# A change to a kernel

A Trainium2 kernel in raw Bass. Each change is traced through the code before it is run; then its result is given, and at the end why.

## The inputs

From the reference program:

~~~python
kernel_name = 'mk_gnn_preln_d2_gnn_r8_4c0f3e'
~~~

The reference program's inputs, by name, type and shape:

~~~text
x: float32 [12500, 160]
src: int32 [212500]
dst: int32 [212500]
edge_attr_16: float32 [212500, 16]
edge_attr_3: float32 [212500, 3]
edge_attr_4: float32 [212500, 4]
edge_attr_64: float32 [212500, 64]
node_vec1: float32 [12500, 1]
L0_gnn_Wfc1: float32 [16, 64]
L0_gnn_Wfc2: float32 [64, 192]
L0_gnn_Wsc0: float32 [64, 64]
L0_gnn_Wsc1: float32 [32, 32]
L0_gnn_Wl1_0: float32 [64, 64]
L0_gnn_Wl1_1: float32 [32, 32]
L0_gnn_Wl2_s: float32 [96, 64]
L0_gnn_Wl2_v: float32 [96, 32]
L0_gnn_Wa: float32 [96, 1]
L1_gnn_W_skip0: float32 [64, 96]
L1_gnn_W_skip1: float32 [32, 32]
L1_gnn_W_nl0: float32 [64, 64]
L1_gnn_W_nl1: float32 [32, 32]
L1_gnn_W_fc1: float32 [64, 64]
L1_gnn_W_fc2: float32 [64, 224]
L1_gnn_W_out_s: float32 [96, 96]
L1_gnn_W_out_v: float32 [128, 32]
~~~

## The kernel

This version passes the check below. Parts that the changes do not touch are left out, as marked.

~~~python
from contextlib import ExitStack
import numpy as np
import concourse.bass as bass
from concourse import mybir
F32 = mybir.dt.float32
BF16 = mybir.dt.bfloat16
I32 = mybir.dt.int32
ALU = mybir.AluOpType
ACT = mybir.ActivationFunctionType
AX = mybir.AxisListType
P = 128
N_NODES = 12500
N_EDGES = 212500
NBLK = -(-N_NODES // P)
SPARE = NBLK
N_PAD = NBLK * P
N_TAB = (NBLK + 1) * P
CHUNK_TILES = 8
CHUNK = CHUNK_TILES * P
NCHUNK = -(-N_EDGES // CHUNK)
E_PAD = NCHUNK * CHUNK
NCOL = NCHUNK * CHUNK_TILES
# ... lines 23 to 28 left out
ST_TILES = 2
# ... lines 30 to 40 left out
NST = N_EDGES // ST + NBLK
# ... lines 42 to 46 left out
MID = NCHUNK - NCHUNK0
MID_STEPS = 2 * MID
BLOCK_LAG = 5
# ... lines 50 to 55 stand in the diff
assert TURN % GROUP == 0 and NST % GROUP == 0 and HELD % GROUP == 0
assert PER_TURN % 2 == 0 and MID % 2 == 0 and NBLK + BLOCK_LAG <= MID_STEPS + 2 and NCHUNK % SLOTS == 0
assert NHI * NLO >= NBIN and NCOL % PIECE == 0
assert E_PAD - N_EDGES >= ST and NST <= 1024 and NST % 2 == 0 and N_TAB > N_PAD
# ... lines 60 to 75 left out
L0.out_cols = 161
L0.kchunks = [128] * 4
L0.hot_bufs, L0.prod_bufs, L0.res_bufs, L0.add_lag = 4, 4, 3, 4
L0.accs, L0.stores, L0.store_lag = 6, 2, 6
L1 = Layer()
L1.n = 1
L1.fc_in, L1.wnum, L1.nsh, L1.meta = 64, 224, 3, 5
L1.w_cols = ((0, 224),)
L1.w_scale = ((0, 64, 1 / DENOM), (64, 128, SQRT3 / DENOM), (128, 192, 1 / DENOM), (192, 224, SQRT3 * 2.0 ** -0.5 / DENOM))
L1.skip_cols = (96, 96)
L1.agg = 640
L1.pw = 448
L1.pieces_at = 0
L1.hot0 = (288, 160)
# ... lines 90 to 97 stand in the diff
    _l.sh_at, _l.key_at, _l.idx_at, _l.width = _l.wnum, _l.wnum + 3, _l.wnum + 4, _l.wnum + 5
def turns(eng, steps, slots, body, tail=0, upto=None):
    assert steps % slots == 0
    end = steps // slots if upto is None else upto
    for it in range(2):
# ... lines 103 to 107 left out
    for step in range(end * slots, steps + tail):
# ... lines 109 to 111 left out
def build(nc, t, out):
    est = ExitStack()
    g = Shared()
    with est:
        def sb(name, shape, dt, ctx=est):
            return ctx.enter_context(nc.sbuf_tensor(name, shape, dt))
        def sem(name, ctx=est):
            return ctx.enter_context(nc.semaphore(name))
        def dram(name, shape, dt):
            return nc.dram_tensor(name, shape, dt, kind="Internal").ap()
        g.ps = [est.enter_context(nc.psum_tensor(f"bank{i}", [P, 512], F32)) for i in range(2)]
        g.ps2 = [est.enter_context(nc.psum_tensor(f"pair{i}", [P, 2, 512], F32)) for i in range(3)]
        g.sorted_rows = [dram(f"sorted_rows{l.n}", (E_PAD, l.width), I32) for l in (L0, L1)]
        g.feat_tab = [dram(f"feat_tab{l.n}", (N_PAD, D), F32) for l in (L0, L1)]
        g.agg_tab = [dram(f"agg_tab{l.n}", (N_TAB, l.agg), F32) for l in (L0, L1)]
        g.skip_tab = dram("skip_tab", (N_PAD, sum(L1.skip_cols)), F32)
# ... lines 128 to 131 left out
        g.ones_f = sb("ones_f", [P, P], F32)
        g.lower_bf = sb("lower_bf", [P, P], BF16)
        g.upper_bf = sb("upper_bf", [P, P], BF16)
        g.iota_bin = sb("iota_bin", [P, NBIN], BF16)
# ... lines 136 to 143 left out
        g.w_out = [sb(f"w_out{l.n}", [P, len(l.kchunks), l.out_cols], F32) for l in (L0, L1)]
# ... lines 145 to 151 left out
        g.count_c = [sb(f"count_c{n}", [NHI * NLO, 1], F32) for n in range(2)]
        g.bin_start = [sb(f"bin_start{n}", [1, NBIN], F32) for n in range(2)]
        g.hi1 = sb("hi1", [P, NCOL + CHUNK_TILES], BF16)
# ... lines 155 to 177 left out
def weight_loads(t, g):
    placed = []
    def rows_into(l, row, src, col):
        n, done = src.shape[0], 0
        while done < n:
            r = row + done
            k = min(n - done, P - r % P)
            placed.append((g.w_out[l.n][r % P:r % P + k, r // P, col:col + src.shape[1]], src[done:done + k, :]))
            done += k
    rows_into(L0, 96, t["L0_gnn_Wl2_s"][0:64, :], 0)
    rows_into(L0, 96, t["L0_gnn_Wa"][0:64, :], 160)
    for m in range(3):
        rows_into(L0, 32 * m, t["L0_gnn_Wl2_v"][64:96, :], 64 + 32 * m)
# ... lines 191 to 201 stand in the diff
                rows_into(L1, row, t["L1_gnn_W_out_s"][64:96, :], 0)
            else:
                i = 3 - j - k
                plus = (i, j, k) in ((0, 1, 2), (1, 2, 0), (2, 0, 1))
                rows_into(L1, row, t["L1_gnn_W_out_v"][96:128, :] if plus else g.neg_cross[:, :], 96 + 32 * i)
# ... lines 207 to 211 left out
    for l, name1, name2 in ((L0, "L0_gnn_Wfc1", "L0_gnn_Wfc2"), (L1, "L1_gnn_W_fc1", "L1_gnn_W_fc2")):
        for h in range(2):
            fc.append((g.w1[l.n][h * l.fc_in:(h + 1) * l.fc_in, 64 * h:64 * h + 64], t[name1]))
            col = 0
            for a, b in l.w_cols:
                fc.append((g.w2[l.n][64 * h:64 * h + 64, col:col + b - a], t[name2][:, a:b]))
                col += b - a
# ... lines 219 to 221 left out
def wide(a, n, w):
    return a.rearrange("p (o b) -> p o b", o=1).to_broadcast([P, n, w])
def tall(a, n, w):
    return a.rearrange("p (k o) -> p k o", o=1).to_broadcast([P, n, w])
def rank_buffers(l, sb, sem, g, bank, hi, place, group=HALF, c0=0, iota=None):
    r = Shared()
    r.l, r.bank, r.hi, r.place, r.group, r.c0 = l, bank, hi, place, group, c0
    r.iota = g.iota_bin[:, :] if iota is None else iota
    r.hot = [sb(f"bin_hot{s}", [P, CHUNK_TILES, NBIN], BF16) for s in range(2)]
    r.count = [sb(f"bin_count{s}", [P, NBIN], BF16) for s in range(2)]
    r.prod = sb("bin_prod", [P, CHUNK_TILES, NBIN], F32)
    r.red = sb("bin_red", [P, CHUNK_TILES], F32)
    r.same = sb("same", [P, group * CHUNK_TILES, CHUNK_TILES], BF16)
    r.below = sb("below", [P, group * CHUNK_TILES, CHUNK_TILES], BF16)
    r.inpart = sb("inpart", [P, group * CHUNK_TILES], F32)
# ... lines 237 to 244 left out
def bin_one_hot(dve, r, g, c, s, free):
    if free is not None:
        dve.wait_ge(r.prod_ready, free)
    dve.tensor_tensor(r.hot[s][:, :, :], wide(r.iota, CHUNK_TILES, NBIN),
                      tall(r.hi[:, bass.ds((c + r.c0) * CHUNK_TILES, CHUNK_TILES)], CHUNK_TILES, NBIN),
                      ALU.is_equal).then_inc(r.hot_made, 1)
# ... lines 251 to 264 left out
def rank_reduce(dve, r, c, again):
# ... lines 266 to 268 left out
    dve.tensor_reduce(r.red[:, :], r.prod[:, :, :], AX.X, ALU.add).then_inc(r.ranked, 1)
# ... lines 270 to 276 left out
def same_in_partition(dve, r, c):
    cols = lambda a: a.rearrange("p (c k) -> p c k", c=r.group)
    group = r.hi[:, bass.ds((c + r.c0) * CHUNK_TILES, r.group * CHUNK_TILES)]
    dve.tensor_tensor(
# ... lines 281 to 283 left out
        ALU.is_equal).then_inc(r.same_ready, 1)
# ... lines 285 to 291 left out
def count_in_partition(dve, r, it, again):
    dve.wait_ge(r.same_ready, it * 3 + 2)
    if again:
        dve.wait_ge(r.ranked, it * 2 * r.group)
    dve.tensor_reduce(r.inpart[:, :], r.below[:, :, :], AX.X, ALU.add).then_inc(r.same_ready, 1)
    dve.wait_ge(r.same_ready, it * 3 + 3)
def offsets_from_start(pe, r, g, first=True):
    return pe.matmul(r.bank[:, 0:NBIN], g.ones_f[0:1, :], g.bin_start[r.l.n][:, :], start=first, stop=False,
                     skip_group_check=True)
# ... lines 301 to 304 left out
def table_buffers(g, l, sb, sem, scratch=None):
# ... lines 306 to 318 left out
def tables_dve(dve, x, g):
# ... lines 320 to 345 left out
    then(dve.tensor_tensor(g.same_block[:, 1:NST], x.blk[:, 1:NST], x.blk[:, 0:NST - 1], ALU.is_equal))
# ... lines 347 to 349 left out
def tables_pe(pe, x, g):
    pe.wait_ge(x.tab, 6)
    pe.matmul(g.ps2[0][0:NBLK, 0, 0:1], g.upto_f[0:NBLK, 0:NBLK], x.tiles_c[:, :], start=True,
              stop=True).then_inc(x.tab_mm, 1)
    pe.wait_ge(x.tab, 8)
    for k, w in enumerate((g.ones_f[0:NBLK, :], x.count_w[:, :], x.tiles_w[:, :])):
        for h in range(2):
            last = pe.matmul(g.ps2[k][:, h, 0:HST], w, x.done[0:NBLK, h * HST:(h + 1) * HST], start=True, stop=True)
    last.then_inc(x.tab_mm, 1)
    pe.wait_ge(x.tab, 11)
def weight_tile(pe, l, g, out, hT, k):
    h = slice(64 * (k // HALF), 64 * (k // HALF) + 64)
    return pe.matmul(out, hT[h, k % HALF * P:(k % HALF + 1) * P], g.w2[l.n][h, :], start=True, stop=True)
def sort_edges(nc, t, g):
    with ExitStack() as ctx:
        def sb(name, shape, dt):
            return ctx.enter_context(nc.sbuf_tensor(f"{name}_e", shape, dt))
# ... lines 367 to 370 left out
        (s_zero, s_const, s_in, s_fc, s_w, s_wz, s_neg, s_scaled, digit, piece_hot, piece_used, bin_step, start_mm, masks,
         turned_here0, turned_here1, meta_here0, meta_here1, hid_ready, hT_ready, w_ready, evicted, copied) = (
            sem(x) for x in (
                "s_zero", "s_const", "s_in", "s_fc", "s_w", "s_wz", "s_neg", "s_scaled", "digit", "piece_hot", "piece_used",
# ... lines 375 to 380 left out
            sem(x) for x in ("stat", "root_ready", "h_ready", "t_ready", "nT_ready", "mm_ready", "feat_ready"))
        stored = [sem(f"stored{s}") for s in range(2)]
        scratch = sb("scratch", [P, 4 * NCOL], I32)
# ... lines 384 to 389 stand in the diff
        hot_lo = [sb(f"hot_lo{s}", [P, PIECE, NLO], BF16) for s in range(2)]
        mask_k = sb("mask_k", [NHI * NLO, CHUNK_TILES], F32)
        mask_h = sb("mask_h", [NHI * NLO, NHI], F32)
        own = sb("own", [NHI * NLO, CHUNK_TILES * NLO], F32)
        by_lo = sb("by_lo", [NHI * NLO, NLO], F32)
        spread = sb("spread", [NHI * NLO, NHI, NLO], F32)
# ... lines 396 to 410 left out
        r = rank_buffers(L0, sb, sem, g, g.ps[0], hi0, place, iota=g.ps[0][:, P:P + NBIN])
        iota_made = sem("iota_made")
        x = table_buffers(g, L0, sb, sem, scratch[:, :].bitcast(F32))
        fc, plain, placed = weight_loads(t, g)
# ... lines 415 to 422 stand in the diff
        ns, nv = S0 + L0.skip_cols[0], V0 + L0.skip_cols[1]
        block = ctx.enter_context(nc.Block())
        def behind(fn):
            def run_(step, it, s):
                if step is not None and not 0 <= step - 1 < NCHUNK:
# ... lines 428 to 443 left out
        def _(sp):
            for n, name in enumerate(("dst", "src")):
                sp.dma_start(keys[n], t[name]).then_inc(s_key[n], 16)
            sp.wait_ge(s_wz, 2)
            for dst, src in fc:
                sp.dma_start(dst, src).then_inc(s_fc, 16)
            sp.dma_start(attr[:, :], t["node_vec1"]).then_inc(s_in, 16)
            sp.dma_start(g.x_sb[:, :, :], t["x"].rearrange("p (n d) -> p n d", d=D)).then_inc(s_in, 16)
            for dst, src in plain:
                sp.dma_start(dst, src).then_inc(s_w, 16)
            sp.dma_start(g.neg_cross[:, :], t["L1_gnn_W_out_v"][96:128, :]).then_inc(s_neg, 16)
            sp.wait_ge(s_wz, 6)
            sp.wait_ge(s_neg, 17)
            for dst, src in placed:
                sp.dma_start(dst, src).then_inc(s_w, 16)
            def chunk(step, it, s):
                c = it * SLOTS + s
                if step is None or step < NCHUNK:
# ... lines 462 to 467 left out
                    sp.dma_start(meta[s % 2][:, :, :],
                                 lanes(t["meta0"][bass.ds(c * P, P), :], SMALL_LANES)).then_inc(meta_here[s % 2], 16)
                b = nodes(2)(step, it, s)
                if b is not None:
                    _, b, q, use = b
                    sp.wait_ge(feat_ready, b + 1)
                    sp.dma_start(g.feat_tab[0][bass.ds(b * P, P), :], feat[q][:, :]).then_inc(stored[q], 16)
            turns(sp, NCHUNK, SLOTS, chunk, upto=NODE_TURNS)
# ... lines 476 to 478 left out
        def _(pool):
# ... lines 480 to 483 left out
            for m in (g.ones_f, g.lower_bf, g.upper_bf):
# ... lines 485 to 487 left out
            pool.memset(g.hi1[:, NCOL:], 0.0).then_inc(s_zero, 1)
            for m in g.w_out:
# ... lines 490 to 493 left out
            pool.iota(g.iota_bin[:, :], [[1, NBIN]], base=0, channel_multiplier=0,
# ... lines 495 to 504 left out
                               base=0, pattern=[[-1, P]], channel_multiplier=1).then_inc(s_const, 1)
            pool.affine_select(out=g.tri[:, :, :], in_=g.tri[:, :, :], compare_op=ALU.is_gt, fill=0.0,
                               base=0, pattern=[[1, CHUNK_TILES], [-1, CHUNK_TILES]],
# ... lines 508 to 514 stand in the diff
                c = it * SLOTS + s
                pool.wait_ge(copied, c + 1)
                pool.wait_ge(evicted, c * 4 + 4)
                pool.wait_ge(r.place_here, c + 1)
                settle(pool, g.passed)
                for k in range(CHUNK_TILES):
                    pool.indirect_dma_start(
                        out=g.sorted_rows[0], out_offset=bass.IndirectOffsetOnAxis(ap=place[s][:, k:k + 1], axis=0),
                        in_=rows[s][:, k, :], in_offset=None).then_inc(rows_sent[s], 16)
            turns(pool, NCHUNK, SLOTS, scatter)
            for s in range(SLOTS):
                pool.wait_ge(rows_sent[s], CHUNK_TILES * 16 * (NCHUNK // SLOTS))
        @block.scalar
        def _(act):
# ... lines 529 to 536 left out
            def evict(step, it, s):
# ... lines 538 to 540 left out
                for n, i in enumerate(PAIRS):
# ... lines 542 to 552 left out
            def step_(step, it, s):
# ... lines 554 to 560 left out
                if step is None or step < NCHUNK:
# ... lines 562 to 564 left out
            turns(act, NCHUNK, SLOTS, step_, tail=1, upto=NODE_TURNS)
        @block.vector
        def _(dve):
            def digits(n):
                d = DIGITS * n
# ... lines 570 to 576 stand in the diff
                        dve.tensor_scalar(whole, keys[n], shift, None, ALU.logical_shift_right).then_inc(digit, 1)
                    else:
                        dve.tensor_scalar(whole, keys[n], 7, NLO - 1, ALU.logical_shift_right,
                                          ALU.bitwise_and).then_inc(digit, 1)
# ... lines 581 to 599 stand in the diff
                                  .to_broadcast([q, CHUNK_TILES, NLO]), ALU.mult).then_inc(bin_step, 1)
                dve.wait_ge(bin_step, 5 * n + 1)
                dve.tensor_reduce(by_lo[:, :], own[:, :].rearrange("p (k l) -> p l k", l=NLO), AX.X,
                                  ALU.add).then_inc(bin_step, 1)
                dve.wait_ge(bin_step, 5 * n + 2)
                dve.tensor_tensor(spread[:, :, :],
                                  by_lo[:, :].rearrange("p (o l) -> p o l", o=1).to_broadcast([q, NHI, NLO]),
                                  mask_h[:, :].rearrange("p (h o) -> p h o", o=1).to_broadcast([q, NHI, NLO]),
                                  ALU.mult).then_inc(bin_step, 1)
                dve.wait_ge(start_mm, 2 * n + 1)
                dve.tensor_copy(g.count_c[n][:, :], small[n][0:q, 0:1]).then_inc(bin_step, 1)
                dve.wait_ge(start_mm, 2 * n + 2)
                dve.tensor_copy(g.bin_start[n][:, :], small[n][0:1, 8:8 + NBIN]).then_inc(bin_step, 1)
            q = NHI * NLO
            dve.wait_ge(s_const, 8)
            dve.tensor_reduce(mask_k[:, :], g.ident[0:q, 0:q].rearrange("p (k h) -> p k h", h=NHI), AX.X,
                              ALU.add).then_inc(masks, 1)
# ... lines 617 to 628 stand in the diff
                    dve.tensor_scalar(g.w2[l.n][:, a:b], g.w2[l.n][:, a:b], c, None, ALU.mult).then_inc(s_scaled, 1)
            dve.wait_ge(s_in, 32)
            for k, c in enumerate((64.0 ** -0.5, 32.0 ** -0.5, 96.0 ** -0.5)):
# ... lines 632 to 643 left out
            def node_stats(st, b, q, use):
                xb = g.x_sb[:, bass.ds(b, 1), :].rearrange("p o d -> p (o d)")
# ... lines 646 to 671 left out
            def node_finish(st, b, q, use):
# ... lines 673 to 680 left out
                xs = g.x_sb[:, bass.ds(b, 1), 0:S0].rearrange("p o d -> p (o d)")
                xv = g.x_sb[:, bass.ds(b, 1), S0:D].rearrange("p o (v m) -> p (o m) v", m=3)
# ... lines 683 to 685 left out
            def step_(step, it, s):
# ... lines 687 to 690 left out
                if step is None or step < NCHUNK:
# ... lines 692 to 701 left out
                if step is None or step < NCHUNK:
# ... lines 703 to 709 left out
                if b is not None:
                    node_finish(*b)
                if s == 0 and (step is None or step < NCHUNK):
# ... lines 713 to 745 stand in the diff
            def hidden(step, it, s):
                c = it * SLOTS + s
                pe.wait_ge(turned_here[s % 2], 16 * (it * 2 + s // 2 + 1))
# ... lines 749 to 751 left out
            def weights(step, it, s):
                c = it * SLOTS + s
                pe.wait_ge(hT_ready, c + 1)
                for n in (0, 2):
                    if step is None or step >= 1:
                        pe.wait_ge(evicted, c * 4 + n - 2)
                    for k in range(2):
                        for i in PAIRS[n:n + 2]:
                            mm = weight_tile(pe, L0, g, w_bank[i][:, k * L0.wnum:(k + 1) * L0.wnum], hT[s % 2], 2 * i + k)
                    mm.then_inc(w_ready, 2)
# ... lines 762 to 777 left out
            def step_(step, it, s):
# ... lines 779 to 781 left out
                    tables_pe(pe, x, g)
                if step is None or step < NCHUNK:
                    if step is None or step >= 1:
# ... lines 785 to 790 stand in the diff
                if b is not None:
                    node_turn(*b)
                behind(weights)(step, it, s)
# ... lines 794 to 799 stand in the diff
    ns, nv = S0 + L1.skip_cols[0], V0 + L1.skip_cols[1]
    nk = len(L0.kchunks)
    def behind(lag, fn):
# ... lines 803 to 812 left out
    with ExitStack() as ctx:
        def sb(name, shape, dt):
            return ctx.enter_context(nc.sbuf_tensor(f"{name}_c", shape, dt))
        def sem(name):
            return ctx.enter_context(nc.semaphore(f"{name}_c"))
        agg = [sb(f"agg{s}", [P, nk * P], F32) for s in range(DEEP)]
        aggT = [sb(f"aggT{s}", [P, nk, P], F32) for s in range(2)]
# ... lines 820 to 845 left out
        r = rank_buffers(L1, sb, sem, g, g.ps[0], g.hi1, place, 2, NCHUNK0)
# ... lines 847 to 853 left out
        def _(sp):
# ... lines 855 to 858 left out
            def load_meta(c, h):
                sp.dma_start(meta[h][:, :, :],
                             lanes(t["meta1"][bass.ds((c + NCHUNK0) * P, P), :], SMALL_LANES)).then_inc(meta_here[h], 16)
            def load_agg(step, it, s):
# ... lines 863 to 865 left out
                sp.dma_start(agg[s][:, 0:L0.agg], g.agg_tab[0][bass.ds(b * P, P), :]).then_inc(here[s], 16)
# ... lines 867 to 916 left out
        def _(pe):
# ... lines 918 to 935 left out
            def weights(step, it, s):
                for odd in range(2):
                    w = chunk(step, it, s, odd)
                    if w is not None:
# ... lines 940 to 943 left out
                        for k in range(2):
                            for i in PAIRS[2 * odd:2 * odd + 2]:
                                mm = weight_tile(pe, L1, g, w_bank[i][:, k * L1.wnum:(k + 1) * L1.wnum], hT[h], 2 * i + k)
                        mm.then_inc(w_ready, 2)
            def trans(step, it, s):
# ... lines 949 to 954 left out
                for k, n in enumerate(L0.kchunks):
                    mm = pe.transpose(agg_bank[0:n, k * P:(k + 1) * P], agg[s][:, k * P:k * P + n], g.ident[:, :])
                mm.then_inc(t_ready, 1)
            def product(step, it, s):
# ... lines 959 to 962 left out
                for k, n in enumerate(L0.kchunks):
                    mm = pe.matmul(res[:, 0:L0.out_cols], aggT[s % 2][0:n, k, :], g.w_out[0][0:n, k, :],
                                   start=(k == 0), stop=(k == nk - 1))
                mm.then_inc(mm_ready, 1)
# ... lines 967 to 1058 left out
        def _(dve):
            bin_hot(nc, dve, r, g, 0, 0, None)
            tables_dve(dve, x, g)
            for s in range(DEEP):
                dve.memset(agg[s][:, L0.agg:nk * P], 0.0).then_inc(padded, 1)
# ... lines 1064 to 1099 left out
            def add_conv(step, it, s):
# ... lines 1101 to 1107 left out
                dve.tensor_tensor(c[:, 2:3], c[:, 1:2], g.attr_s[:, 2, bass.ds(b, 1)], ALU.mult).then_inc(chain, 1)
# ... lines 1109 to 1146 left out
def messages(nc, t, l, g):
    used = []
    with ExitStack() as ctx:
        def sb(name, shape, dt):
            return ctx.enter_context(nc.sbuf_tensor(f"{name}_m{l.n}", shape, dt))
# ... lines 1152 to 1157 left out
        hot = [sb(f"hot{s}", [P, ST_TILES, 1 if sends else 4, P], F32) for s in range(l.hot_bufs)]
        prods = l.prod_bufs
        prod = [sb(f"prod{s}", [P, ST_TILES, l.pw], F32) for s in range(prods)]
# ... lines 1161 to 1166 left out
        if sends:
# ... lines 1168 to 1183 left out
            r = rank_buffers(L1, sb, sem, g, g.ps2[2][:, 0, :], g.hi1, place, PER_TURN, iota=iota[:, 0:NBIN])
# ... lines 1185 to 1208 left out
        def _(sp):
            def group(step, it, s):
# ... lines 1211 to 1264 left out
        def _(pe):
# ... lines 1266 to 1272 left out
            def prepare(step, it, s):
# ... lines 1274 to 1283 left out
                for part, at in ((1, 1), (2, 4)):
                    w = window(step, it, s, at)
                    if w is not None:
# ... lines 1287 to 1290 left out
                        for k in range(2):
                            for i in PAIRS[2 * part - 2:2 * part]:
                                mm = weight_tile(pe, L1, g, w_bank[i][:, k * L1.wnum:(k + 1) * L1.wnum], hT[h], 2 * i + k)
                        mm.then_inc(w_ready, 2)
            def sums(step, it, s):
# ... lines 1296 to 1302 left out
                if sends:
                    for k in range(ST_TILES):
                        mm = pe.matmul(out[:, 0, :], hot[s % l.hot_bufs][:, k, 0, :], prod[s % prods][:, k, 0:l.agg],
                                       start=(k == 0), stop=(k == ST_TILES - 1))
                    mm.then_inc(sum_ready, 1)
                    return
                at, n0 = l.hot0
                per = 5
# ... lines 1311 to 1331 stand in the diff
                prepare(step, it, s)
                stage(2, sums)(step, it, s)
            turns(pe, STEPS, TURN, step_, tail=2, upto=NST // TURN)
# ... lines 1335 to 1338 left out
        def _(act):
            def scale_hot(step, it, s):
                u = it * TURN + s
                act.wait_ge(hot_ready, u + 1)
                if step is None or step >= l.hot_bufs:
                    act.wait_ge(sum_ready, u - l.hot_bufs + 1)
                for k in range(ST_TILES):
                    for q in range(3):
                        ins = act.activation(hot[s % l.hot_bufs][:, k, 1 + q, :], hot[s % l.hot_bufs][:, k, 0, :], ACT.Copy,
                                             scale=rows[s % HELD][:, k, l.sh_at + q:l.sh_at + q + 1].bitcast(F32))
                ins.then_inc(hot_scaled, 1)
            def outer(step, it, s):
                u = it * TURN + s
                act.wait_ge(part_ready, u * 2 + 1)
                if step is None or step >= prods:
                    act.wait_ge(sum_ready, u - prods + 1)
                for k in range(ST_TILES):
                    for m in range(3):
                        at = l.outer_at + S0 * m
                        ins = act.activation(prod[s % prods][:, k, at:at + S0], part[s % 2][:, k, 0:S0], ACT.Copy,
                                             scale=rows[s % HELD][:, k, l.sh_at + m:l.sh_at + m + 1].bitcast(F32))
                ins.then_inc(outer_ready, 1)
            def load_turned(c, h):
                act.dma_start(turned[h][:, :],
                              lanes(t["turned1"][bass.ds(c * 2 * L1.fc_in, 2 * L1.fc_in), :], WIDE_LANES)
# ... lines 1364 to 1368 left out
            def load_meta(c, h):
                act.dma_start(meta[h][:, :, :],
                              lanes(t["meta1"][bass.ds(c * P, P), :], SMALL_LANES)).then_inc(meta_here[h], 16)
# ... lines 1372 to 1441 left out
        def _(dve):
# ... lines 1443 to 1497 left out
            def one_hots(step, it, s):
                u = it * TURN + s
                dve.wait_ge(rows_here[s % HELD], 16 * (use(it, s, HELD) + 1))
                if step is None or step >= l.hot_bufs:
                    dve.wait_ge(sum_ready, u - l.hot_bufs + 1)
                    if not sends:
                        dve.wait_ge(hot_scaled, u - l.hot_bufs + 1)
                dve.scalar_tensor_tensor(
                    hot[s % l.hot_bufs][:, :, 0, :], wide(iota, ST_TILES, P), g.base_node[:, bass.ds(u, 1)],
                    rows[s % HELD][:, :, l.key_at:l.key_at + 1].bitcast(F32).to_broadcast([P, ST_TILES, P]),
                    ALU.add, ALU.is_equal).then_inc(hot_ready, 1)
            def forms(s):
                w = rows[s % HELD][:, :, 0:l.wnum].bitcast(F32)
                f, out_p = feat[s % len(feat)], prod[s % prods]
                def scalars(wcol, pcol, d):
                    return dve.tensor_tensor(
                        out_p[:, :, pcol:pcol + 64 * d].rearrange("p k (q c) -> p k q c", q=2)[:, :, :, 0:32],
                        w[:, :, wcol:wcol + 64].rearrange("p k (q c) -> p k q c", q=2),
                        f[:, :, 0:S0].rearrange("p k (q c) -> p k q c", q=2), ALU.mult)
                def vectors(wcol, pcol, m0, m1, d):
                    n = m1 - m0
                    return dve.tensor_tensor(
                        out_p[:, :, pcol:pcol + 32 * d * n].rearrange("p k (m c) -> p k m c", m=n)[:, :, :, 0:32],
                        w[:, :, wcol:wcol + 32].rearrange("p k (o c) -> p k o c", o=1).to_broadcast([P, ST_TILES, n, 32]),
                        f[:, :, S0 + 32 * m0:S0 + 32 * m1].rearrange("p k (m c) -> p k m c", m=n), ALU.mult)
                return w, f, scalars, vectors
            def first_products(step, it, s):
                u = it * TURN + s
                w, f, scalars, vectors = forms(s)
                dve.wait_ge(feat_here[s % RING], 16 * ST_TILES * (use(it, s, RING) + 1))
                if step is None or step >= prods:
                    dve.wait_ge(sum_ready, u - prods + 1)
                if sends:
# ... lines 1531 to 1535 left out
                    dve.tensor_tensor(
                        half[:, :, S0:].rearrange("p k (m c) -> p k m c", m=3),
                        w[:, :, 160:192].rearrange("p k (o c) -> p k o c", o=1).to_broadcast([P, ST_TILES, 3, 32]),
# ... lines 1539 to 1547 stand in the diff
                _, _, scalars, vectors = forms(s)
                if sends:
                    half = part[s % 2]
                    vectors(0, 0, 0, 3, 1)
# ... lines 1552 to 1558 left out
                else:
                    p0 = l.pieces_at
                    vectors(192, p0, 0, 3, 3)
                    vectors(160, p0 + 160, 0, 2, 3)
                    vectors(160, p0 + 32, 2, 3, 1).then_inc(prod_ready, 1)
            def add_up(step, it, s):
# ... lines 1565 to 1570 left out
                prev, same = acc[(s - 1) % l.accs], g.same_block[:, bass.ds(u, 1)]
# ... lines 1572 to 1581 left out
            if sends:
                dve.wait_ge(r.summed, NCHUNK0)
                dve.tensor_copy(g.bin_start[1][:, :], r.bank[0:1, 0:NBIN]).then_inc(r.summed, 1)
                dve.wait_ge(r.summed, NCHUNK0 + 1)
    clear(nc, used)
def node_sums(nc, l, g, extra):
    nk = len(l.kchunks)
# ... lines 1589 to 1595 left out
    with ExitStack() as ctx:
        def sb(name, shape, dt):
            return ctx.enter_context(nc.sbuf_tensor(f"{name}_s{l.n}", shape, dt))
        def sem(name):
            return ctx.enter_context(nc.semaphore(f"{name}_s{l.n}"))
        e = Shared()
        e.l = l
        e.agg = [sb(f"agg{s}", [P, nk * P], F32) for s in range(DEEP)]
        e.aggT = [sb(f"aggT{s}", [P, nk, P], F32) for s in range(2)]
        e.here = [sem(f"here{s}") for s in range(DEEP)]
        e.t_ready, e.aT_ready, e.mm_ready, e.done = (sem(x) for x in ("t_ready", "aT_ready", "mm_ready", "done"))
        if l.agg < nk * P:
# ... lines 1608 to 1615 left out
        def _(sp):
            def step_(step, it, s):
                b = it * DEEP + s
                if step is None or step < NBLK:
                    if step is None or step >= DEEP:
                        sp.wait_ge(e.t_ready, b - DEEP + 1)
                    sp.dma_start(e.agg[s][:, 0:l.agg], g.agg_tab[l.n][bass.ds(b * P, P), :]).then_inc(e.here[s], 16)
# ... lines 1623 to 1627 left out
        def _(pe):
            e.pe_first(pe)
            def trans(step, it, s):
                b = it * DEEP + s
                if step is not None and l.agg < nk * P:
# ... lines 1633 to 1636 left out
                for k, n in enumerate(l.kchunks):
                    mm = pe.transpose(g.ps2[s % 2][0:n, k // 4, (k % 4) * P:(k % 4 + 1) * P],
                                      e.agg[s][:, k * P:k * P + n], g.ident[:, :])
                mm.then_inc(e.t_ready, 1)
            def product(step, it, s):
                b = it * DEEP + s
                pe.wait_ge(e.aT_ready, b + 1)
# ... lines 1644 to 1651 stand in the diff
                behind(1, product)(step, it, s)
            turns(pe, FULL, DEEP, step_, tail=NBLK - FULL + 1)
        @block.scalar
        def _(act):
            def move(step, it, s):
# ... lines 1657 to 1661 left out
                ins = act.activation(e.aggT[s % 2][:, 0:min(full, 4), :],
                                     g.ps2[s % 2][:, 0, 0:min(full, 4) * P].rearrange("p (k c) -> p k c", c=P), ACT.Copy)
                if l.n == 1:
                    ins = act.activation(e.aggT[s % 2][:, 4, :], g.ps2[s % 2][:, 1, 0:P], ACT.Copy)
# ... lines 1666 to 1671 left out
        def _(dve):
            e.dve_first(dve)
            if l.agg < nk * P:
                for s in range(DEEP):
                    dve.memset(e.agg[s][:, l.agg:nk * P], 0.0).then_inc(padded, 1)
# ... lines 1677 to 1679 left out
def node_sums1(nc, out, g):
    l = L1
    def extra(e, sb, sem):
# ... lines 1683 to 1691 left out
        def load(sp, step, it, s):
# ... lines 1693 to 1695 left out
            sp.dma_start(skip[s][:, :], g.skip_tab[bass.ds(b * P, P), :]).then_inc(skip_here[s], 16)
# ... lines 1697 to 1702 left out
        def finish(dve, step, it, s):
# ... lines 1704 to 1708 left out
            dve.tensor_tensor(pre[s % 2][:, :], g.ps[s % 2][:, 0:192], skip[s][:, :], ALU.add).then_inc(pre_ready, 1)
# ... lines 1710 to 1719 left out
            dve.tensor_tensor(y[s][:, :], res_sb[s % 2][:, :], g.x_sb[:, bass.ds(b, 1), :].rearrange("p o d -> p (o d)"),
# ... lines 1721 to 1725 left out
        def store(sp, step, it, s):
            b = it * DEEP + s
            sp.wait_ge(e.done, b + 1)
            sp.dma_start(out[bass.ds(b * P, P), :], y[s][:, :]).then_inc(stored[s], 16)
        e.store = store
    node_sums(nc, L1, g, extra)
WEIGHTS = ["L0_gnn_Wfc1", "L0_gnn_Wfc2", "L0_gnn_Wsc0", "L0_gnn_Wsc1", "L0_gnn_Wl1_0", "L0_gnn_Wl1_1", "L0_gnn_Wl2_s",
           "L0_gnn_Wl2_v", "L0_gnn_Wa", "L1_gnn_W_skip0", "L1_gnn_W_skip1", "L1_gnn_W_nl0", "L1_gnn_W_nl1",
           "L1_gnn_W_fc1", "L1_gnn_W_fc2", "L1_gnn_W_out_s", "L1_gnn_W_out_v"]
# ... lines 1735 to 1741 stand in the diff
def _turned(attr):
    w = attr.shape[1]
    v = _padded(attr, 1).reshape(NCHUNK, P, 2, CHUNK_TILES // 2, w)
    return np.ascontiguousarray(v.transpose(0, 2, 4, 3, 1).reshape(NCHUNK * 2 * w, CHUNK_TILES // 2 * P))
def kernel(**inputs):
    import concourse.bacc as _bacc
    from concourse.bass_utils import run_bass_kernel_spmd as _run
    a = {k: np.ascontiguousarray(v) for k, v in inputs.items()}
    arrays = {k: a[k] for k in WEIGHTS}
    def by_block(v):
        v = np.concatenate([v, np.zeros((N_PAD - v.shape[0], v.shape[1]), v.dtype)])
        return np.ascontiguousarray(v.reshape(NBLK, P, -1).transpose(1, 0, 2).reshape(P, -1))
    def by_chunk(v):
        v = np.concatenate([v, np.full(E_PAD - v.shape[0], N_PAD, v.dtype)])
        return np.ascontiguousarray(v.reshape(NCHUNK, P, CHUNK_TILES).transpose(1, 0, 2).reshape(P, -1))
# ... lines 1757 to 1759 left out
    arrays["dst"] = by_chunk(a["dst"])
    arrays["meta0"] = _in_lanes(_meta(a["edge_attr_4"], a["dst"], a["src"]).reshape(NCHUNK * P, -1), P, SMALL_LANES)
    meta1 = np.concatenate([_meta(a["edge_attr_3"], a["src"], a["dst"]), np.zeros((2 * CHUNK, L1.meta), np.int32)])
    arrays["meta1"] = _in_lanes(meta1.reshape((NCHUNK + 2) * P, -1), P, SMALL_LANES)
    arrays["turned0"] = _in_lanes(_turned(a["edge_attr_16"]), 2 * L0.fc_in, SMALL_LANES)
    turned1 = np.concatenate([_turned(a["edge_attr_64"]), np.ones((6 * L1.fc_in, HALF * P), np.float32)])
    arrays["turned1"] = _in_lanes(turned1, 2 * L1.fc_in, WIDE_LANES)
    nc = _bacc.Bacc("TRN2", target_bir_lowering=False, num_devices=1)
    t = {k: nc.dram_tensor("in_" + k, v.shape, mybir.dt.from_np(v.dtype), kind="ExternalInput").ap() for k, v in arrays.items()}
    out = nc.dram_tensor("out_x", (N_PAD, D), F32, kind="ExternalOutput").ap()
    build(nc, t, out)
    r = _run(nc, [{"in_" + k: v for k, v in arrays.items()}], core_ids=[0])
    return r.results[0]["out_x"][0:N_NODES]
~~~

## The check

Each version is built for the chip and then run in the instruction-level simulator with its race detector on. The run must end, and the outputs must be finite and agree with the reference within bounds. A version can fail by a data race, a semaphore race, a deadlock, NaN or inf, wrong values, a read of memory that it has not written, or a refusal by the build. The simulator fills memory that was never written with NaN and refuses most reads of bytes that still belong to an earlier tile.

## Change 1, to the kernel above

~~~diff
--- before.py
+++ after.py
@@ -50,6 +50,7 @@
 SKIP_LAG, END_LAG = 2, 5
 NHI, NLO = 13, 8
 PIECE = 64
+LATE = NCOL // (NCHUNK // 4)
 DIGITS = 6
 TABLE_STEPS = 18
 WIDE_LANES, SMALL_LANES = 8, 4
@@ -90,8 +91,11 @@
 L1.hots = [(("p", 0), 2, ("4", 1), 3, ("p", 1), 4, ("3", 0), 5, ("4", 2), 6),
            (("4", 0), 0, ("p", 0), 2, ("p", 1), 4, ("4", 2), 6, ("3", 1), 8),
            (("4", 0), 0, ("3", 2), 1, ("p", 0), 2, ("4", 1), 3, ("p", 1), 4)]
+L1.bank_of = (0, 1, 1, 0)
+L1.turn_of = (0, 0, 1, 1)
 L1.out_cols = 192
 L1.kchunks = [128] * 5
+L1.spans = [(0, 160), (96, 192), (96, 192), (96, 192), (0, 160)]
 L1.hot_bufs, L1.prod_bufs, L1.res_bufs, L1.add_lag = 4, 3, 3, 4
 L1.accs, L1.stores, L1.store_lag = 12, 4, STORE_LAG
 for _l in (L0, L1):
@@ -191,11 +195,13 @@
         rows_into(L0, L0.outer_at + 64 * m, t["L0_gnn_Wl2_v"][0:64, :], 64 + 32 * m)
         rows_into(L0, L0.inner_at + 32 * m, t["L0_gnn_Wl2_s"][64:96, :], 0)
         rows_into(L0, L0.inner_at + 32 * m, t["L0_gnn_Wa"][64:96, :], 160)
-    rows_into(L1, 96, t["L1_gnn_W_out_s"][0:64, :], 0)
+    sums_row = lambda group, q: 320 * L1.bank_of[group] + 64 * q + 32 * L1.turn_of[group]
+    for q in range(2):
+        rows_into(L1, sums_row(0, q), t["L1_gnn_W_out_s"][32 * q:32 * q + 32, :], 0)
     for k in range(3):
-        rows_into(L1, 32 * k, t["L1_gnn_W_out_v"][64:96, :], 96 + 32 * k)
+        rows_into(L1, sums_row(0, 2 + k), t["L1_gnn_W_out_v"][64:96, :], 96 + 32 * k)
         for q, (what, j) in enumerate(L1.hots[k][0::2]):
-            row = 160 * (k + 1) + 32 * q
+            row = sums_row(k + 1, q)
             if what == "p":
                 rows_into(L1, row, t["L1_gnn_W_out_v"][32 * j:32 * j + 32, :], 96 + 32 * k)
             elif what == "3":
@@ -384,6 +390,7 @@
         keys = [scratch[:, n * NCOL:(n + 1) * NCOL] for n in range(2)]
         whole = scratch[:, 2 * NCOL:3 * NCOL]
         digit_hi, digit_lo = (scratch[:, 3 * NCOL:4 * NCOL].bitcast(BF16)[:, n * NCOL:(n + 1) * NCOL] for n in range(2))
+        late_hi, late_lo = (sb(f"late_{x}", [P, NCOL], BF16)[:, :] for x in ("hi", "lo"))
         hi0 = sb("hi0", [P, NCOL], BF16)
         hi = [hi0, g.hi1]
         hot_hi = [sb(f"hot_hi{s}", [P, PIECE, NHI], BF16) for s in range(2)]
@@ -415,8 +422,8 @@
         all_w = 16 * (len(plain) + len(placed))
         hid = g.ps[1]
         w_bank = [g.ps2[0][:, 0, :], g.ps2[0][:, 1, :], g.ps2[1][:, 0, :], g.ps2[1][:, 1, :]]
-        bins = [g.ps2[n][0:NHI * NLO, 0, 0:CHUNK_TILES * NLO] for n in range(2)]
-        small = [g.ps2[n][:, 1, :] for n in range(2)]
+        bins = [g.ps2[0][0:NHI * NLO, 0, 0:CHUNK_TILES * NLO], g.ps[0][0:NHI * NLO, 2 * P:2 * P + CHUNK_TILES * NLO]]
+        small = [g.ps2[0][:, 1, :], g.ps[0][:, 3 * P:4 * P]]
         turn_bank, out_bank = g.ps2[2][:, 0, :], g.ps2[2][:, 1, :]
         NPIECE = NCOL // PIECE
         NODE_TURNS = NBLK // 2
@@ -508,7 +515,7 @@
                                channel_multiplier=0).then_inc(s_const, 1)
             pool.iota(g.iota_n[:, :], [[1, P]], base=0, channel_multiplier=0,
                       allow_small_or_imprecise_dtypes=True).then_inc(s_const, 1)
-            pool.wait_ge(piece_hot, 2 * NPIECE)
+            pool.wait_ge(piece_hot, NPIECE)
             pool.iota(x.iota_u, [[1, NST]], base=0, channel_multiplier=0,
                       allow_small_or_imprecise_dtypes=True).then_inc(x.iota_ready, 1)
             def scatter(step, it, s):
@@ -570,7 +577,8 @@
                 dve.wait_ge(s_key[n], 16)
                 if n == 1:
                     dve.wait_ge(piece_hot, NPIECE)
-                for i, (shift, out) in enumerate(((7, hi[n][:, 0:NCOL]), (10, digit_hi), (None, digit_lo))):
+                for i, (shift, out) in enumerate(((7, hi[n][:, 0:NCOL]), (10, late_hi if n else digit_hi),
+                                                  (None, late_lo if n else digit_lo))):
                     if d + i > 0:
                         dve.wait_ge(digit, d + 2 * i)
                     if shift is not None:
@@ -581,19 +589,26 @@
                     dve.wait_ge(digit, d + 2 * i + 1)
                     dve.tensor_copy(out, whole).then_inc(digit, 1)
                 dve.wait_ge(digit, d + DIGITS)
-            def piece_hots(n):
-                for i in range(NPIECE):
-                    j = n * NPIECE + i
+            def piece_hots():
+                for j in range(NPIECE):
                     if j >= 2:
                         dve.wait_ge(piece_used, j - 1)
-                    cols = slice(i * PIECE, (i + 1) * PIECE)
+                    cols = slice(j * PIECE, (j + 1) * PIECE)
                     dve.tensor_tensor(hot_hi[j % 2][:, :, :], wide(g.iota_bin[:, 0:NHI], PIECE, NHI),
                                       tall(digit_hi[:, cols], PIECE, NHI), ALU.is_equal)
                     dve.tensor_tensor(hot_lo[j % 2][:, :, :], wide(g.iota_bin[:, 0:NLO], PIECE, NLO),
                                       tall(digit_lo[:, cols], PIECE, NLO), ALU.is_equal).then_inc(piece_hot, 1)
+            def late_hots(step, it):
+                if step is None or it >= 1:
+                    dve.wait_ge(piece_used, it + NPIECE)
+                cols = bass.ds(it * LATE, LATE)
+                dve.tensor_tensor(hot_hi[0][:, 0:LATE, :], wide(g.iota_bin[:, 0:NHI], LATE, NHI),
+                                  tall(late_hi[:, cols], LATE, NHI), ALU.is_equal)
+                dve.tensor_tensor(hot_lo[0][:, 0:LATE, :], wide(g.iota_bin[:, 0:NLO], LATE, NLO),
+                                  tall(late_lo[:, cols], LATE, NLO), ALU.is_equal).then_inc(piece_hot, 1)
             def bin_counts(n):
                 q = NHI * NLO
-                dve.wait_ge(piece_used, (n + 1) * NPIECE)
+                dve.wait_ge(piece_used, NPIECE + n * (NCOL // LATE))
                 dve.tensor_tensor(own[:, :].rearrange("p (k l) -> p k l", l=NLO),
                                   bins[n].rearrange("p (k l) -> p k l", l=NLO),
                                   mask_k[:, :].rearrange("p (k o) -> p k o", o=1)
@@ -617,12 +632,9 @@
             dve.tensor_reduce(mask_h[:, :], g.ident[0:q, 0:q].rearrange("p (k h) -> p h k", h=NHI), AX.X,
                               ALU.add).then_inc(masks, 1)
             digits(0)
-            piece_hots(0)
-            digits(1)
-            piece_hots(1)
+            piece_hots()
             dve.wait_ge(masks, 2)
             bin_counts(0)
-            bin_counts(1)
             dve.wait_ge(s_fc, 16 * len(fc))
             for l in (L0, L1):
                 for a, b, c in l.w_scale:
@@ -713,33 +725,45 @@
                     same_in_partition(dve, r, c)
                     below_in_partition(dve, r, g, it)
                     count_in_partition(dve, r, it, step is None or step >= SLOTS)
+                if s == 1 and (step is None or step < NCHUNK):
+                    if step is not None and step == 1:
+                        digits(1)
+                    late_hots(step, it)
+                if step is not None and step == NCHUNK:
+                    bin_counts(1)
             turns(dve, NCHUNK, SLOTS, step_, tail=1, upto=NODE_TURNS)
         @block.tensor
         def _(pe):
-            def piece_sums(n):
-                for i in range(NPIECE):
-                    j = n * NPIECE + i
+            def piece_sums():
+                for j in range(NPIECE):
                     pe.wait_ge(piece_hot, j + 1)
                     for q in range(PIECE // CHUNK_TILES):
                         cols = slice(q * CHUNK_TILES, (q + 1) * CHUNK_TILES)
-                        mm = pe.matmul(bins[n], hot_hi[j % 2][:, cols, :].rearrange("p k h -> p (k h)"),
+                        mm = pe.matmul(bins[0], hot_hi[j % 2][:, cols, :].rearrange("p k h -> p (k h)"),
                                        hot_lo[j % 2][:, cols, :].rearrange("p k l -> p (k l)"),
-                                       start=(i == 0 and q == 0),
-                                       stop=(i == NPIECE - 1 and q == PIECE // CHUNK_TILES - 1))
+                                       start=(j == 0 and q == 0),
+                                       stop=(j == NPIECE - 1 and q == PIECE // CHUNK_TILES - 1))
                     mm.then_inc(piece_used, 1)
+            def late_sums(step, it):
+                pe.wait_ge(piece_hot, it + (NPIECE + 1))
+                for q in range(LATE // CHUNK_TILES):
+                    cols = slice(q * CHUNK_TILES, (q + 1) * CHUNK_TILES)
+                    mm = pe.matmul(bins[1], hot_hi[0][:, cols, :].rearrange("p k h -> p (k h)"),
+                                   hot_lo[0][:, cols, :].rearrange("p k l -> p (k l)"), start=False, stop=True,
+                                   skip_group_check=True)
+                mm.then_inc(piece_used, 1)
             def starts(n):
                 pe.wait_ge(bin_step, 5 * n + 3)
                 pe.matmul(small[n][0:NHI * NLO, 0:1], spread[:, :, :].rearrange("p h l -> p (h l)"),
-                          g.ones_f[0:NHI * NLO, 0:1], start=True, stop=True).then_inc(start_mm, 1)
+                          g.ones_f[0:NHI * NLO, 0:1], start=(n == 0), stop=True,
+                          skip_group_check=(n == 1)).then_inc(start_mm, 1)
                 pe.wait_ge(bin_step, 5 * n + 4)
                 pe.matmul(small[n][0:1, 8:8 + NBIN], g.count_c[n][:, :], g.before_f[0:NHI * NLO, 0:NBIN],
-                          start=True, stop=True).then_inc(start_mm, 1)
+                          start=(n == 0), stop=True, skip_group_check=(n == 1)).then_inc(start_mm, 1)
                 pe.wait_ge(bin_step, 5 * n + 5)
-            piece_sums(0)
-            piece_sums(1)
+            piece_sums()
             pe.wait_ge(s_const, 8)
-            for n in range(2):
-                starts(n)
+            starts(0)
             iota_to(pe, g, r.iota, NBIN)
             offsets_from_start(pe, r, g, first=False).then_inc(iota_made, 1)
             pe.wait_ge(s_scaled, 9)
@@ -785,6 +809,8 @@
                         pe.wait_ge(r.prod_ready, c)
                         count_up(pe, r, (s - 1) % 2, g.upper_bf).then_inc(r.summed, 1)
                     pe.wait_ge(r.hot_ready, c + 1)
+                    if s == 2:
+                        late_sums(step, it)
                     count_up(pe, r, s % 2, g.lower_bf).then_inc(r.rank_ready, 1)
                     hidden(step, it, s)
                 b = nodes(0)(step, it, s)
@@ -794,6 +820,8 @@
                 b = nodes(1)(step, it, s)
                 if b is not None:
                     node_product(*b)
+                if step is not None and step == NCHUNK:
+                    starts(1)
             turns(pe, NCHUNK, SLOTS, step_, tail=1, upto=NODE_TURNS)
     clear(nc, used)
 def middle(nc, t, g):
@@ -1311,21 +1339,17 @@
                 for k in range(ST_TILES):
                     for q in range(4):
                         if q == 0:
-                            rhs, col, n = prod[s % prods][:, k, at:at + n0], 0, n0
+                            rhs, d = prod[s % prods][:, k, at:at + n0].rearrange("p (n c) -> p n c", n=per), 1
                         else:
                             spots = l.hots[q - 1][1::2]
                             d = spots[1] - spots[0]
                             assert all(b - a == d for a, b in zip(spots, spots[1:]))
                             p0 = l.pieces_at + 32 * spots[0]
-                            col, n = n0 + (q - 1) * 32 * per, 32 * per
-                            rhs = prod[s % prods][:, k, p0:p0 + 32 * d * per]
-                            if d > 1:
-                                rhs = rhs.rearrange("p (n c) -> p n c", n=per)[:, :, 0:32]
-                        bank, col = col // 320, col % 320
-                        dst = out[:, bank, col:col + n]
-                        if q > 0 and d > 1:
-                            dst = dst.rearrange("p (n c) -> p n c", n=per)
-                        mm = pe.matmul(dst, hot[s % l.hot_bufs][:, k, q, :], rhs, start=(k == 0 and col == 0),
+                            rhs = prod[s % prods][:, k, p0:p0 + 32 * d * per].rearrange(
+                                "p (n c) -> p n c", n=per)[:, :, 0:32]
+                        turn = 32 * l.turn_of[q]
+                        dst = out[:, l.bank_of[q], :].rearrange("p (n c) -> p n c", n=per)[:, :, turn:turn + 32]
+                        mm = pe.matmul(dst, hot[s % l.hot_bufs][:, k, q, :], rhs, start=(k == 0 and q < 2),
                                        stop=(k == ST_TILES - 1), skip_group_check=True)
                 mm.then_inc(sum_ready, 1)
             def step_(step, it, s):
@@ -1539,9 +1563,9 @@
                         f[:, :, S0:D].rearrange("p k (m c) -> p k m c", m=3), ALU.mult).then_inc(part_ready, 1)
                 else:
                     at = l.hot0[0]
-                    scalars(0, at + 96, 1)
+                    scalars(0, at, 1)
                     scalars(64, l.pieces_at + 64, 2)
-                    vectors(128, at, 0, 3, 1)
+                    vectors(128, at + 64, 0, 3, 1)
             def other_products(step, it, s):
                 u = it * TURN + s
                 out_p = prod[s % prods]
@@ -1644,8 +1668,9 @@
                 if step is None or step >= 2:
                     pe.wait_ge(e.pre_ready, b - 1)
                 for k, n in enumerate(l.kchunks):
-                    mm = pe.matmul(g.ps[s % 2][:, 0:l.out_cols], e.aggT[s % 2][0:n, k, :], g.w_out[l.n][0:n, k, :],
-                                   start=(k == 0), stop=(k == nk - 1))
+                    a, b_ = l.spans[k]
+                    mm = pe.matmul(g.ps[s % 2][:, a:b_], e.aggT[s % 2][0:n, k, :], g.w_out[l.n][0:n, k, a:b_],
+                                   start=(k == 0), stop=(k == nk - 1), skip_group_check=True)
                 mm.then_inc(e.mm_ready, 1)
             def step_(step, it, s):
                 behind(0, trans)(step, it, s)
@@ -1735,7 +1760,8 @@
 def _padded(v, fill):
     return np.concatenate([v, np.full((E_PAD - v.shape[0],) + v.shape[1:], fill, v.dtype)])
 def _meta(sh, key, idx):
-    parts = [_padded(sh, 1).view(np.int32), _padded(key, N_PAD)[:, None], _padded(idx, 0)[:, None]]
+    apart = np.arange(E_PAD - N_EDGES, dtype=np.int32) * (N_NODES // (E_PAD - N_EDGES))
+    parts = [_padded(sh, 1).view(np.int32), _padded(key, N_PAD)[:, None], np.concatenate([idx.astype(np.int32), apart])[:, None]]
     return np.ascontiguousarray(np.concatenate([p.astype(np.int32) for p in parts], axis=1))
 def _in_lanes(v, rows, n):
     return np.ascontiguousarray(v.reshape(-1, n, rows // n, v.shape[1]).transpose(0, 2, 1, 3).reshape(v.shape))
~~~

### Trace

1. The diff, in order.
 - Constants: `LATE`, `L1.bank_of`, `L1.turn_of` and `L1.spans` are new.
 - `weight_loads`: rows of `w_out[1]` are renumbered by `sums_row`.
 - Sort buffers: new `late_hi`, `late_lo`. `bins[1]` and `small[1]` move from `g.ps2[1]` to `g.ps[0]` columns 256:320 and 384:512.
 - Pool: the wait before `x.iota_u` falls from `2 * NPIECE` to `NPIECE`.
 - DVE: `digits(1)` moves to step 1, `late_hots` runs at s == 1, and `bin_counts(1)` runs at step NCHUNK.
 - PE: `late_sums` runs at s == 2 and `starts(1)` at step NCHUNK, both with `start=False`.
 - Messages: `sums` interleaves two groups per bank; `scalars` and `vectors` columns move.
 - `node_sums`: the product uses column spans.
 - Host: padded indices are spread.

2. Numbers. 212500 / 1024 rounds up to NCHUNK = 208, so NCOL = 1664 and NPIECE = 26. `it * 2 + s // 2 + 1` with `s % 2` gives four slots, so there are 52 trips. LATE = 1664 // 52 = 32, and 52 * 32 = 1664 covers every column. LATE // 8 gives four matmuls per trip.

3. Does `late_hots` overwrite `hot_hi[0]` early? At it = 0 there is no wait in it, but `bin_counts(0)` already waited for `piece_used` 26. At it = 1 it waits for 27, which the first `late_sums` posts at step 2. In a middle trip it = 20 waits for 46, posted by trip 19. At it = 51 it waits for 77. All count correctly.

4. Does PE read the hots after they are made? `late_sums` waits for `it + 27`. The early pieces leave `piece_hot` at 26, and trip 0 makes 27 at DVE step 1; PE asks at step 2. Trip 51 makes 78 at step 205, read at 206. `bin_counts(1)` waits for 26 + 52 = 78. DVE never needs a late sum from a step later than its own, so these waits form no cycle.

5. Do the `start=False` writes into `g.ps[0]` begin clean? Column ranges are separate: ranks at 0:NBIN, iota at 128:128+NBIN, bins at 256:320, starts at 384 and from 392. `offsets_from_start(..., first=False)` already relied on `iota_to` having opened this bank. The Trainium skill's page on PSUM says `first_mm` clears the whole 2 KiB bank over the quadrants written, and that a later matmul overwrites where the bit is clear. `iota_to` is left out, but its output and the rank bank span all partitions, so the existing overwrite needs a clear on all four quadrants. `late_sums` follows it: its first matmul on trip 0 overwrites, and all its later ones add. The columns of `small[1]` stay clear until `starts(1)`, and its second product uses columns other than 384.

6. Can PE hit `g.ps[0]` while DVE reads it? DVE reads iota when making a hot and reads ranks after `rank_ready`. `late_sums` stands after `pe.wait_ge(r.hot_ready, c + 1)` and before the `count_up` that posts `rank_ready`. That is the same window in which `count_up` writes the bank, after the prior product's `prod_ready` wait. At step 208 PE issues no further rank matmul. `bin_counts(1)` reads after 78 and after the rank work of chunk 207, whose body is left out. `starts(1)` then alternates with DVE through `bin_step` 8, 9, 10 and `start_mm` 3, 4.

7. Are the digits intact? `digits(1)` has d = 6, so its waits run from 6 to 12, after `digits(0)` reached 6. It reads `keys[1]`, words 1664:3328 of scratch, writes `whole`, words 3328:4992, and fills `g.hi1`, `late_hi` and `late_lo`. Its last wait, `digit` 12, precedes the first `late_hots`. The early digits in words 4992:6656 are not rewritten by it.

8. Does another owner use that scratch before step 1? `table_buffers` receives the same `scratch`, and Pool may write `x.iota_u` once `piece_hot` is 26, before `digits(1)`. If `iota_u` sits within words 0:1664 or the early digit words, its last reader is covered by 26, since NST = 928 words fits either. If it or an early table buffer sits over `keys[1]` or `whole`, the result is a race or wrong counts. The layout lines and the step of `tables_dve` are left out. No printed line shows an overlap, so this stays an open risk.

9. The two new [P, 1664] BF16 buffers add 6656 bytes per partition. The total cannot be formed from printed lines.

10. L1 sums. Groups 0 and 3 take bank 0, groups 1 and 2 bank 1. Destination columns are 64n + 32·turn for n = 0..4, which tile 0:320. `start` at k = 0 for q = 0 opens bank 0 and for q = 1 opens bank 1; q = 2 and q = 3 find clear bits on their own columns and overwrite. For k = 1 all add. The split by five needs `out` to be 320 wide; its definition is left out, though the L0 call `out[:, 0, :]` against an `l.agg` wide operand shows that it is a view cut to width. Group 0 reads `at:at+160`, now scalars at 0:64 and vectors at 64:160, agreeing with `sums_row(0, q)` and `sums_row(0, 2 + k)`.

11. Do the spans cover all non-zero weights?
 - Chunk 0 holds rows 0, 64, 96 with scalar columns 0:96 and row 32 with ("4",0), k = 2, i = 1, columns 128:160. Span 0:160 covers them.
 - Chunk 1 rows 128, 160, 192, 224 use 96:128, 160:192, 128:160, 96:128.
 - Chunk 2 rows 256, 288, 320, 352 use 160, 160, 96, 160 onward.
 - Chunk 3 rows 384, 416, 448, 480 use 160, 128, 96, 128 onward.
 - Chunk 4 rows 512 and 608 use 0:96; row 544 uses 96:128; row 576 uses 128:160.
 All fit. Columns 160:192 first appear in chunk 1, where bits cleared by chunk 0's start make it overwrite. Columns 0:96 are only in chunks 0 and 4, which add properly.

12. Host padding: 212992 − 212500 = 492 entries, stride 12500 // 492 = 25, last index 12275. It is in bounds. Their key stays N_PAD, so they land in the spare block. `all_w` follows the list lengths, so the one extra placed load is counted.

13. Weighing. The semaphore counts, bank bits, row map and spans all close. The riskiest new access is the delayed read of `keys[1]` in shared scratch beside the earlier `iota_u`; nothing printed closes it fully, and only the `piece_hot` 26 wait covers the early digits. The riskiest access that does close is `late_sums` in the rank bank, closed by the `hot_ready` wait before it and `rank_ready` after it. The forecast is a pass, with the scratch overlay as the main doubt.

Verdict before the run: it passes the check (chance of passing: 69 in 100).

### Result

The version passed the check. It also gave the right result on a Trainium2 chip.

## Why change 1 passed

A near version failed with a data race:

~~~text
PsumBankConflict: PSUM bank conflict (core 0): PE WRITE(bank0) and the earlier DVE READ(bank0) both use PSUM bank 0, partitions 0-31, and nothing orders them: the earlier instruction is DVE instruction #137 and engine PE is only synchronized with DVE instructions through #134.
Prior Instruction I-1606 : DVE TensorTensor wait:S[bin_prod_ready_e]>=3 out=[dt.bfloat16@bin_hot0_e_set:[[800, 128], [1, 800]]] in=[dt.float32@bank0_set+128:[[512, 128], [0, 8], [1, 100]], dt.bfloat16@hi0_e_set+32:[[1664, 128], [1, 8], [0, 100]]] op=AluOpType.is_equal  update:S[bin_hot_made_e]++1
[cut]
~~~

From that version to this one (the hunks that bear on the fault; 7 others are left out):

~~~diff
--- before.py
+++ after.py
@@ -805,4 +810,6 @@
                         count_up(pe, r, (s - 1) % 2, g.upper_bf).then_inc(r.summed, 1)
                     pe.wait_ge(r.hot_ready, c + 1)
+                    if s == 2:
+                        late_sums(step, it)
                     count_up(pe, r, s % 2, g.lower_bf).then_inc(r.rank_ready, 1)
                     hidden(step, it, s)
@@ -814,6 +821,4 @@
                 if b is not None:
                     node_product(*b)
-                if s == 3 and (step is None or step < NCHUNK):
-                    late_sums(step, it)
                 if step is not None and step == NCHUNK:
                     starts(1)
~~~

The most fragile placement is `late_sums` in `g.ps[0]`. That bank also holds `r.iota` at columns `P:P + NBIN`, which DVE reads in every `bin_one_hot`.

The deciding rule comes from the message and from the Trainium skill's page on PSUM. PE and DVE accesses to one bank and quadrant need an order, even at disjoint columns.

The near version called `late_sums` under `if s == 3`, after `node_product`, behind no wait for the next hot. Its message shows DVE I-1606 reading `bank0_set+128` and `hi0_e_set+32`. Column 32 is chunk 4, so this is the hot that follows chunk 3. PE was synchronized only through DVE #134, and the read was #137.

Here the call stands under `if s == 2`, directly after `pe.wait_ge(r.hot_ready, c + 1)`, so DVE has finished reading iota for chunk c. It stands before `count_up(...).then_inc(r.rank_ready, 1)`, in the window where the lower `count_up` already writes the bank. PE completes matmuls in program order, so `rank_ready` also covers the late matmuls. That the next hot is held until `rank_ready` rests on left-out DVE lines; the passing run agrees.

The simulator passed it, and the chip gave the right result.

The trace in hindsight. The forecast was right. Step 6 decided it: it placed `late_sums` between the `hot_ready` wait and the `rank_ready` post, and named DVE's iota read.

Step 12 is false at "the one extra placed load". The old `rows_into(L1, 96, ...)` of 64 rows split at row 128 into two loads, and the new code makes two loads of 32 rows, so none is added.

Step 8 left the scratch overlay open on left-out lines; the pass and the chip result settle it as harmless. Steps 5, 6 and 10 also leaned on left-out lines, for `iota_to`, for the last chunk's rank work and for the width of `out`.

To carry over. When matmuls are added to a PSUM bank that another engine also reads as a constant, find every such read and check that the new call stands between the wait that ends one read and the post that permits the next; disjoint columns do not help.
